# Fused scale-and-ReLU in the layer norm, and GINE edge pass rebalanced between the vector and scalar engines

A Trainium2 kernel in raw Bass, reviewed for correctness before it was run.

## The reference

~~~python
import numpy as np
import jax
import jax.numpy as jnp
def _softmax(x, axis=-1):
    return jax.nn.softmax(x, axis=axis)
def _gelu(x):
    return jax.nn.gelu(x, approximate=True)
def _silu(x):
    return jax.nn.silu(x)
def _sigmoid(x):
    return jax.nn.sigmoid(x)
def _layernorm(x, axis=-1, eps=1e-05):
    m = jnp.mean(x, axis=axis, keepdims=True)
    v = jnp.var(x, axis=axis, keepdims=True)
    return (x - m) / jnp.sqrt(v + eps)
def _scatter_add(tgt, idx, src, axis=0):
    return tgt.at[idx].add(src)
def _segment_sum(src, seg, n):
    return jax.ops.segment_sum(src, seg, n)
kernel_name = 'mk_gnn_preln_d2_gnn_r32_71ac7e'
def setup_inputs(seed: int=0):
    np.random.seed(seed)
    _w = jnp.asarray
    def _rec_inputs():
        import jax
        import jax.numpy as jnp
        _gk = jax.random.key(seed)
        x = -0.000202 + 1 * jax.random.normal(jax.random.fold_in(_gk, 1), (3125, 128), jnp.float32)
        _s = jax.random.randint(jax.random.fold_in(_gk, 2), (25000,), 0, 3125, jnp.int32)
        _d = jax.random.randint(jax.random.fold_in(_gk, 3), (25000,), 0, 3125, jnp.int32)
        _loop = jnp.arange(3125, dtype=jnp.int32)
        src = jnp.concatenate([_s, _d, _loop])
        dst = jnp.concatenate([_d, _s, _loop])
        _o = jnp.argsort(dst, stable=True)
        src = src[_o]
        dst = dst[_o]
        edge_attr_128 = 5.93493e-05 + 1.00006 * jax.random.normal(jax.random.fold_in(_gk, 11), (53125, 128), jnp.float32)
        return (x, src, dst, edge_attr_128)
    x, src, dst, edge_attr_128 = _rec_inputs()
    def _L0_gnn_setup():
        import jax, jax.numpy as jnp
        import numpy as np
        N_NODES = 50000
        def sage_conv(x, src, dst, Wl, bl, Wr, n_nodes):
            msg = x[src]
            summed = jax.ops.segment_sum(msg, dst, num_segments=n_nodes)
            ones = jnp.ones((src.shape[0], 1), dtype=x.dtype)
            cnt = jax.ops.segment_sum(ones, dst, num_segments=n_nodes)
            agg = summed / jnp.maximum(cnt, 1.0)
            return agg @ Wl.T + bl + x @ Wr.T
        key = jax.random.key(seed)
        ks = jax.random.split(key, 12)
        d = 128
        E = 25000
        x = jax.random.normal(ks[0], (N_NODES, d), dtype=jnp.float32)
        edge_index = jax.random.randint(ks[1], (2, E), 0, N_NODES, dtype=jnp.int64)
        s = 0.05
        mk = lambda k: jax.random.normal(k, (d, d), dtype=jnp.float32) * s
        return {'x': x, 'edge_index': edge_index, 'W1l': mk(ks[2]), 'b1': jnp.zeros((d,), jnp.float32), 'W1r': mk(ks[3]), 'W2l': mk(ks[4]), 'b2': jnp.zeros((d,), jnp.float32), 'W2r': mk(ks[5]), 'W3l': mk(ks[6]), 'b3': jnp.zeros((d,), jnp.float32), 'W3r': mk(ks[7])}
    _L0_gnn_all = _L0_gnn_setup()
    _L0_gnn_in = {k: v for k, v in _L0_gnn_all.items() if k in ('W1l', 'b1', 'W1r', 'W2l', 'b2', 'W2r', 'W3l', 'b3', 'W3r')}
    del _L0_gnn_all
    def _L1_gnn_setup():
        import jax, jax.numpy as jnp
        import numpy as np
        N = 50000
        E = 18750
        D = 128
        def _mlp(x, W1, b1, W2, b2):
            h = jax.nn.gelu(x @ W1 + b1, approximate=False)
            return h @ W2 + b2
        key = jax.random.key(seed)
        ks = jax.random.split(key, 12)
        s = 1.0 / np.sqrt(D)
        inp = {'x': jax.random.normal(ks[0], (N, D), dtype=jnp.float32), 'edge_index': jax.random.randint(ks[1], (2, E), 0, N, dtype=jnp.int64), 'edge_attr': jax.random.normal(ks[2], (E, D), dtype=jnp.float32), 'We1': jax.random.uniform(ks[3], (D, D), jnp.float32, -s, s), 'be1': jax.random.uniform(ks[4], (D,), jnp.float32, -s, s), 'We2': jax.random.uniform(ks[5], (D, D), jnp.float32, -s, s), 'be2': jax.random.uniform(ks[6], (D,), jnp.float32, -s, s), 'Wu1': jax.random.uniform(ks[7], (D, D), jnp.float32, -s, s), 'bu1': jax.random.uniform(ks[8], (D,), jnp.float32, -s, s), 'Wu2': jax.random.uniform(ks[9], (D, D), jnp.float32, -s, s), 'bu2': jax.random.uniform(ks[10], (D,), jnp.float32, -s, s), 'eps': jnp.zeros((1,), dtype=jnp.float32)}
        return inp
    _L1_gnn_all = _L1_gnn_setup()
    _L1_gnn_in = {k: v for k, v in _L1_gnn_all.items() if k in ('We1', 'be1', 'We2', 'be2', 'Wu1', 'bu1', 'Wu2', 'bu2', 'eps')}
    del _L1_gnn_all
    return {'x': x, 'src': src, 'dst': dst, 'edge_attr_128': edge_attr_128, 'L0_gnn_W1l': _L0_gnn_in['W1l'], 'L0_gnn_b1': _L0_gnn_in['b1'], 'L0_gnn_W1r': _L0_gnn_in['W1r'], 'L0_gnn_W2l': _L0_gnn_in['W2l'], 'L0_gnn_b2': _L0_gnn_in['b2'], 'L0_gnn_W2r': _L0_gnn_in['W2r'], 'L0_gnn_W3l': _L0_gnn_in['W3l'], 'L0_gnn_b3': _L0_gnn_in['b3'], 'L0_gnn_W3r': _L0_gnn_in['W3r'], 'L1_gnn_We1': _L1_gnn_in['We1'], 'L1_gnn_be1': _L1_gnn_in['be1'], 'L1_gnn_We2': _L1_gnn_in['We2'], 'L1_gnn_be2': _L1_gnn_in['be2'], 'L1_gnn_Wu1': _L1_gnn_in['Wu1'], 'L1_gnn_bu1': _L1_gnn_in['bu1'], 'L1_gnn_Wu2': _L1_gnn_in['Wu2'], 'L1_gnn_bu2': _L1_gnn_in['bu2'], 'L1_gnn_eps': _L1_gnn_in['eps']}
def reference(x, src, dst, edge_attr_128, L0_gnn_W1l, L0_gnn_b1, L0_gnn_W1r, L0_gnn_W2l, L0_gnn_b2, L0_gnn_W2r, L0_gnn_W3l, L0_gnn_b3, L0_gnn_W3r, L1_gnn_We1, L1_gnn_be1, L1_gnn_We2, L1_gnn_be2, L1_gnn_Wu1, L1_gnn_bu1, L1_gnn_Wu2, L1_gnn_bu2, L1_gnn_eps):
    import jax
    import jax.numpy as jnp
    def _L0_gnn_ref(x, edge_index, W1l, b1, W1r, W2l, b2, W2r, W3l, b3, W3r):
        import jax, jax.numpy as jnp
        import numpy as np
        N_NODES = 50000
        def sage_conv(x, src, dst, Wl, bl, Wr, n_nodes):
            msg = x[src]
            summed = jax.ops.segment_sum(msg, dst, num_segments=n_nodes)
            ones = jnp.ones((src.shape[0], 1), dtype=x.dtype)
            cnt = jax.ops.segment_sum(ones, dst, num_segments=n_nodes)
            agg = summed / jnp.maximum(cnt, 1.0)
            return agg @ Wl.T + bl + x @ Wr.T
        src, dst = (edge_index[0], edge_index[1])
        n = x.shape[0]
        h = jax.nn.relu(sage_conv(x, src, dst, W1l, b1, W1r, n))
        h = jax.nn.relu(sage_conv(h, src, dst, W2l, b2, W2r, n))
        return sage_conv(h, src, dst, W3l, b3, W3r, n)
    def _L1_gnn_ref(x, edge_index, edge_attr, We1, be1, We2, be2, Wu1, bu1, Wu2, bu2, eps):
        import jax, jax.numpy as jnp
        import numpy as np
        N = 50000
        E = 18750
        D = 128
        def _mlp(x, W1, b1, W2, b2):
            h = jax.nn.gelu(x @ W1 + b1, approximate=False)
            return h @ W2 + b2
        src, dst = (edge_index[0], edge_index[1])
        messages = _mlp(x[src] + edge_attr, We1, be1, We2, be2)
        aggregated = jax.ops.segment_sum(messages, dst, num_segments=x.shape[0])
        return _mlp((1.0 + eps) * x + aggregated, Wu1, bu1, Wu2, bu2)
    edge_index = jnp.stack([src, dst])
    h = jnp.maximum(_layernorm(x, axis=-1), 0.0)
    x = x + _L0_gnn_ref(h, edge_index, L0_gnn_W1l, L0_gnn_b1, L0_gnn_W1r, L0_gnn_W2l, L0_gnn_b2, L0_gnn_W2r, L0_gnn_W3l, L0_gnn_b3, L0_gnn_W3r)
    h = jnp.maximum(_layernorm(x, axis=-1), 0.0)
    x = x + _L1_gnn_ref(h, edge_index, edge_attr_128, L1_gnn_We1, L1_gnn_be1, L1_gnn_We2, L1_gnn_be2, L1_gnn_Wu1, L1_gnn_bu1, L1_gnn_Wu2, L1_gnn_bu2, L1_gnn_eps)
    return x
_drawn_inputs = setup_inputs
def setup_inputs(seed=0):
    import zlib
    import numpy as np
    out = dict(_drawn_inputs(seed))
    spreads = {'L0_gnn_b1': (0.0, 0.371), 'L0_gnn_b2': (0.0, 0.1), 'L0_gnn_b3': (0.0, 0.1)}
    factors = {'L1_gnn_bu1': 2.963}
    for name, (base, spread) in spreads.items():
        noise = np.random.default_rng([zlib.crc32(name.encode()), seed]).standard_normal(out[name].shape)
        drawn = base * np.exp(spread * noise) if base else spread * noise
        out[name] = jnp.asarray(drawn.astype(out[name].dtype))
    for name, factor in factors.items():
        out[name] = (out[name] * factor).astype(out[name].dtype)
    return out
~~~

## The kernel before

This version passed the check below.

Parts that the change does not touch are left out, as marked.

~~~python
from contextlib import ExitStack
import numpy as np
import concourse.bass as bass
from concourse import mybir
ALU = mybir.AluOpType
ACT = mybir.ActivationFunctionType
AX = mybir.AxisListType
F32 = mybir.dt.float32
BF16 = mybir.dt.bfloat16
I32 = mybir.dt.int32
F16 = mybir.dt.float16
P = 128
D = 128
BANK = 512
EPS_LN = 1e-5
class Shapes:
    def __init__(self, n_nodes, n_edges):
        self.N, self.E = n_nodes, n_edges
        self.NP = 125
        self.NB = n_nodes // self.NP
        self.EP = 125
        self.TG = 5
# ... lines 23 to 31 left out
RING = 10
SB_RING = 5
PS_RING = 2
def semaphores(nc, ctx, prefix=""):
    taken = []
    def sem(name):
        taken.append(nc.alloc_semaphore(prefix + name))
# ... lines 39 to 46 left out
def gnn_kernel(nc, t, out):
    s = Shapes(t["x"].shape[0], t["src"].shape[0])
    table = nc.dram_tensor("table", (s.N, D), F32, kind="Internal").ap()
    counts = nc.dram_tensor("counts", (s.NB, s.N), F16, kind="Internal").ap()
    lists = {n: nc.dram_tensor("list_" + n, (P, s.NT + RING), dt, kind="Internal").ap()
             for n, dt in (("src_idx", I32), ("dst_abs", F32), ("dst_rel", F32))}
    engines = (nc.sync, nc.gpsimd, nc.scalar, nc.vector, nc.tensor)
    with ExitStack() as ctx:
        k = {}
        def tensors(ctx, **shapes):
            for name, (shape, dt) in shapes.items():
                again = "_2" if name in k else ""
                k[name] = ctx.enter_context(nc.sbuf_tensor(name + again, shape, dt))
        k["ps"] = ctx.enter_context(nc.psum_tensor("ps", [P, 8 * BANK], F32))
# ... lines 61 to 64 left out
        with ExitStack() as first:
            tensors(first, x=([P, s.NB * D], F32), iota=([P, BANK], F32), iota16=([P, BANK], F16),
                    zeros=([P, BANK], BF16), src_idx=([P, s.NT + RING], I32), dst_abs=([P, s.NT], F32),
                    dst_rel=([P, s.NT], F32))
            prepare(nc, s, t, k)
            save_lists(nc, s, k, lists)
            layer_norm(nc, s, k, "ln0")
        with ExitStack() as dense:
# ... lines 73 to 88 left out
            with nc.Else():
# ... lines 90 to 92 left out
                dense_layers(nc, s, k)
        tensors(ctx, src_idx=([P, s.NT + RING], I32), dst_abs=([P, s.NT], F32), dst_rel=([P, s.NT], F32),
                iota=([P, BANK], F32), zeros=([P, BANK], BF16), cnt1=([1, s.N], F32), hT=([P, s.N], F32),
                aT=([P, s.N + s.W], F32), rcntT=([P, s.N], F32), x=([P, s.NB * D], F32),
# ... lines 97 to 99 left out
        load_second(nc, s, t, k, lists)
        def edges(kind, name):
            for first in range(0, s.CH, 4):
                n = min(4, s.CH - first)
                zero_sums(nc, s, k, n)
                edge_pass(nc, s, t, k, table, kind, (first, n), f"{name}g{first}")
                take_sums(nc, s, k, first, n)
        with nc.If(spill):
            for e in engines:
                e.nop()
            edges("count", "cnt")
            take_counts(nc, s, k)
            turn_rows(nc, s, k, table, None, "turn0")
            for layer in (1, 2, 3):
                edges("sage", f"sage{layer}")
                sage_nodes(nc, s, k, table, layer)
        with nc.Else():
# ... lines 117 to 126 left out
        with nc.Else():
            for e in engines:
                e.nop()
            edge_pass(nc, s, t, k, table, "gine", None, "ginew")
        gine_nodes(nc, s, k, out)
def prepare(nc, s, t, k):
    with ExitStack() as ctx:
        def sb(name, shape, dt=F32):
            return ctx.enter_context(nc.sbuf_tensor(name, shape, dt))
# ... lines 136 to 147 left out
        G, T = s.NG, s.TG
# ... lines 149 to 172 left out
        def _(dve):
            n = [0]
            def step(ins):
                n[0] += 1
                ins.then_inc(ev, 1)
                dve.wait_ge(ev, n[0])
            step(dve.memset(k["src_idx"][:, :], 0))
            dve.wait_ge(edges_in, 32)
            step(dve.tensor_copy(srcf[0:G, :], ed["src"][0:G, :]))
            step(dve.tensor_copy(dstf[0:G, :], ed["dst"][0:G, :]))
            step(dve.tensor_reduce(col[0:G, 0:1], dstf[0:G, :], AX.X, ALU.min))
            step(dve.tensor_reduce(col[0:G, 1:2], dstf[0:G, :], AX.X, ALU.max))
            step(dve.tensor_scalar(relf[0:G, :], dstf[0:G, :], col[0:G, 0:1], None, ALU.subtract))
            step(dve.tensor_scalar(col[0:G, 3:4], col[0:G, 1:2], col[0:G, 0:1], float(s.W), ALU.subtract, ALU.is_ge))
            dve.wait_ge(turned, 1)
            for i, (dst, m) in enumerate((("src_idx", 0), ("dst_abs", 1), ("dst_rel", 2))):
                step(dve.tensor_copy(k[dst][0:s.EP, 0:s.NT].rearrange("p (g j) -> p j g", j=T),
                                     k["ps"][0:s.EP, m * BANK:m * BANK + T * G].rearrange("p (j g) -> p j g", j=T)))
            step(dve.tensor_copy(k["starts"][0:1, :], k["ps"][0:1, 3 * BANK:3 * BANK + G]))
            step(dve.tensor_reduce(viol[0:1, :], k["ps"][0:1, 3 * BANK + G:3 * BANK + 2 * G], AX.X, ALU.max))
            step(dve.tensor_copy(k["spill"][0:1, :], viol[0:1, :]))
            dve.wait_ge(made, 1)
            step(dve.tensor_copy(k["iota"][:, :], iota_i[:, :]))
            step(dve.tensor_copy(k["iota16"][:, :], iota_i[:, :]))
            dve.wait_ge(turned, 2)
            for i, w in enumerate(raw):
                step(dve.tensor_copy(k[w][:, :], k["ps"][:, 4 * BANK + i * D:4 * BANK + (i + 1) * D]))
            step(dve.tensor_scalar(k["eps1"][:, :], k["ps"][:, 6 * BANK:6 * BANK + 1], 1.0, None, ALU.add))
        @block.tensor
        def _(pe):
            pe.wait_ge(made, 4)
            pe.wait_ge(ev, 7)
            for m, a in enumerate((srcf, dstf, relf)):
                for j in range(T):
                    pe.transpose(k["ps"][0:s.EP, m * BANK + j * G:m * BANK + (j + 1) * G],
                                 a[0:G, j:s.EP * T:T], k["ident"][0:G, 0:G])
            pe.transpose(k["ps"][0:1, 3 * BANK:3 * BANK + G], col[0:G, 0:1], k["ident"][0:G, 0:G])
            pe.transpose(k["ps"][0:1, 3 * BANK + G:3 * BANK + 2 * G], col[0:G, 3:4],
                         k["ident"][0:G, 0:G]).then_inc(turned, 1)
            pe.wait_ge(loaded, 16 * 6)
            for i, w in enumerate(raw):
                pe.transpose(k["ps"][:, 4 * BANK + i * D:4 * BANK + (i + 1) * D], raw[w][:, :], k["ident"][:, :])
            pe.wait_ge(small, 16 * 4)
            pe.matmul(k["ps"][:, 6 * BANK:6 * BANK + 1], k["ones"][0:1, :], epst[0:1, 0:1],
                      start=True, stop=True).then_inc(turned, 1)
def layer_norm(nc, s, k, name):
    with ExitStack() as ctx:
        st = ctx.enter_context(nc.sbuf_tensor(name + "_st", [P, 4, s.NB], F32))
        sq = ctx.enter_context(nc.sbuf_tensor(name + "_sq", [P, s.NB, D], F32))
        sem = semaphores(nc, ctx, name)
        dn, rt = sem("_dn"), sem("_rt")
        block = ctx.enter_context(nc.Block())
        x = k["x"][0:s.NP, :].rearrange("p (b d) -> p b d", d=D)
        h = k["hn"][0:s.NP, :].rearrange("p (b d) -> p b d", d=D)
        q = sq[0:s.NP, :, :]
        def bc(i):
            return st[0:s.NP, i, :].rearrange("p (b a) -> p b a", a=1).to_broadcast([s.NP, s.NB, D])
        @block.vector
        def _(dve):
            n = [0]
            def step(ins):
                n[0] += 1
                ins.then_inc(dn, 1)
                dve.wait_ge(dn, n[0])
            step(dve.tensor_reduce(st[0:s.NP, 0, :], x, AX.X, ALU.add))
            step(dve.tensor_scalar(st[0:s.NP, 1, :], st[0:s.NP, 0, :], 1.0 / D, None, ALU.mult))
            step(dve.tensor_tensor(h, x, bc(1), ALU.subtract))
            step(dve.tensor_tensor(q, h, h, ALU.mult))
            step(dve.tensor_reduce(st[0:s.NP, 2, :], q, AX.X, ALU.add))
            step(dve.tensor_scalar(st[0:s.NP, 3, :], st[0:s.NP, 2, :], 1.0 / D, EPS_LN, ALU.mult, ALU.add))
            dve.wait_ge(rt, 1)
            step(dve.reciprocal(st[0:s.NP, 1, :], st[0:s.NP, 0, :]))
            step(dve.tensor_tensor(q, h, bc(1), ALU.mult))
            step(dve.tensor_scalar(h, q, 0.0, None, ALU.max))
        @block.scalar
        def _(act):
            act.wait_ge(dn, 6)
            act.activation(st[0:s.NP, 0, :], st[0:s.NP, 3, :], ACT.Sqrt).then_inc(rt, 1)
def turn_rows(nc, s, k, table, weight, name):
    with ExitStack() as ctx:
        sem = semaphores(nc, ctx, name)
        turned, kept, mixed, out_ready, stored = sem("t"), sem("k"), sem("m"), sem("o"), sem("s")
        g = ctx.enter_context(nc.sbuf_tensor(name + "_g", [P, s.NB, D], F32))
        block = ctx.enter_context(nc.Block())
        per = BANK // D
        nch = -(-s.NB // per)
        @block.tensor
        def _(pe):
            for c in range(nch):
                for b in range(c * per, min(s.NB, (c + 1) * per)):
                    ins = pe.transpose(k["ps"][:, (c % 7) * BANK + (b % per) * D:(c % 7) * BANK + (b % per) * D + s.NP],
                                       k["hn"][0:s.NP, b * D:(b + 1) * D], k["ident"][0:s.NP, 0:s.NP])
                ins.then_inc(turned, 1)
            if weight:
                for b in range(s.NB):
                    if b % per == 0:
                        pe.wait_ge(kept, nch)
                        if b:
                            pe.wait_ge(out_ready, b // per)
                    o = k["ps"][0:s.NP, (7 * BANK + (b % per) * D):(7 * BANK + (b % per + 1) * D)]
                    pe.matmul(o, k["hT"][:, b * s.NP:(b + 1) * s.NP], k[weight][:, :], start=True, stop=False)
                    ins = pe.matmul(o, k["ones"][0:1, 0:s.NP], k["be1"][0:1, :], start=False, stop=True)
                    if b % per == per - 1 or b == s.NB - 1:
                        ins.then_inc(mixed, 1)
        @block.vector
        def _(dve):
            hT = k["hT"][:, :].rearrange("f (b p) -> f b p", b=s.NB)
            for c in range(nch):
                nb = min(per, s.NB - c * per)
                dve.wait_ge(turned, c + 1)
                dve.tensor_copy(hT[:, c * per:c * per + nb, :],
                                k["ps"][:, (c % 7) * BANK:(c % 7) * BANK + nb * D].rearrange(
                                    "f (b q) -> f b q", q=D)[:, :, 0:s.NP]).then_inc(kept, 1)
            if weight:
                for c in range(nch):
                    nb = min(per, s.NB - c * per)
                    dve.wait_ge(mixed, c + 1)
                    dve.tensor_copy(g[0:s.NP, c * per:c * per + nb, :],
                                    k["ps"][0:s.NP, 7 * BANK:7 * BANK + nb * D].rearrange("p (b d) -> p b d", d=D)).then_inc(out_ready, 1)
        @block.sync
        def _(sp):
            src = k["hn"][0:s.NP, :].rearrange("p (b d) -> p b d", d=D)
            if weight:
                src = g[0:s.NP, :, :]
                sp.wait_ge(out_ready, nch)
            sp.dma_start(table.rearrange("(b p) d -> p b d", p=s.NP), src).then_inc(stored, 16)
            sp.wait_ge(stored, 16)
def zero_sums(nc, s, k, n):
    with ExitStack() as ctx:
# ... lines 302 to 315 left out
def tile_loop(eng, s, step):
    n = s.NT // RING
    with eng.Fori(0, n) as i:
        for j in range(RING):
            step(i, j)
    for j in range(s.NT - n * RING):
        step(n, j)
def ahead(s, i, j, d):
    if isinstance(i, int) and i * RING + j + d >= s.NT:
        return None
    return (i, j + d) if j + d < RING else (i + 1, j + d - RING)
def edge_pass(nc, s, t, k, table, kind, chunks, name):
    windowed = chunks is None
    first, n_ch = chunks or (0, 0)
    W = s.W if windowed else sum(chunk(s, first + c) for c in range(n_ch))
    gine, sage = kind == "gine", kind == "sage"
    R, Z = SB_RING, PS_RING
    OR = R if windowed else 1
    LEAD = RING - OR
    TC = s.TG + 1
    dst = k["dst_rel"] if windowed else k["dst_abs"]
    with ExitStack() as ctx:
        def sb(n, shape, dt=F32):
            return ctx.enter_context(nc.sbuf_tensor(name + n, shape, dt))
        sem = semaphores(nc, ctx, name)
        onehot = sb("_oh", [P, OR, W])
        oh_ready, agg_done, added = sem("_oh_ready"), sem("_agg_done"), sem("_added")
        if kind != "count":
            rows = sb("_rows", [P, RING, D])
            slot_idx = sb("_idx", [P, RING], I32)
            slot_ready, started = sem("_slot_ready"), sem("_started")
            gathered = [sem(f"_gathered{j}") for j in range(RING)]
        if gine:
            ea = sb("_ea", [P, 2, s.TG * D])
            eaT = sb("_eaT", [P, R, P])
            pre = sb("_pre", [P, R, D])
            msg = sb("_msg", [P, R, D])
            ea_in = [sem(f"_ea_in{h}") for h in range(2)]
            eaT_ps, eaT_ready = sem("_eaT_ps"), sem("_eaT_ready")
            z_ready, pre_ready, msg_ready = sem("_z_ready"), sem("_pre_ready"), sem("_msg_ready")
        def z_ps(j):
            return k["ps"][0:s.EP, (6 + j % Z) * BANK:(6 + j % Z) * BANK + D]
        def t_ps(j):
            return k["ps"][:, (4 + j % Z) * BANK:(4 + j % Z) * BANK + s.EP]
        block = ctx.enter_context(nc.Block())
        if kind != "count":
            @block.gpsimd
            def _(pool):
                def step(i, j):
                    pool.wait_ge(slot_ready, i * RING + j + 1)
                    pool.sem_inc(started, 1)
                    pool.indirect_dma_start(
                        out=rows[0:s.EP, j, :], out_offset=None, in_=table,
                        in_offset=bass.IndirectOffsetOnAxis(ap=slot_idx[0:s.EP, j:j + 1], axis=0),
                    ).then_inc(gathered[j], 16)
                tile_loop(pool, s, step)
        if gine:
            @block.sync
            def _(sp):
                def load(i, h):
                    g = i * 2 + h
                    sp.wait_ge(eaT_ps, g * s.TG + 1)
                    sp.dma_start(ea[0:s.EP, h, :],
                                 t["edge_attr_128"][bass.ds(g * (s.EP * s.TG), s.EP * s.TG), :].rearrange(
                                     "(p j) d -> p (j d)", j=s.TG)).then_inc(ea_in[h], 16)
                with sp.Fori(0, s.NG // 2) as i:
                    for h in range(2):
                        load(i, h)
                load(s.NG // 2, 0)
        @block.vector
        def _(dve):
            dve.sem_inc(oh_ready, OR)
            if windowed:
                dve.memset(k["aT"][:, :], 0.0).then_inc(added, 2)
            def add_window(i, h):
                g = 2 * i + h
                base = dve.value_load(k["starts"][0:1, bass.ds(g, 1)], min_val=0, max_val=s.N - 1)
                window = k["aT"][:, bass.ds(base, s.W)]
                dve.wait_ge(agg_done, (g + 1) * s.TG + OR)
                dve.wait_ge(added, g + 2)
                dve.tensor_tensor(window, window, k["ps"][:, h * BANK:h * BANK + s.W], ALU.add).then_inc(added, 1)
            if gine:
                dve.sem_inc(pre_ready, R)
            if kind != "count":
                dve.tensor_copy(slot_idx[0:s.EP, 0:LEAD], k["src_idx"][0:s.EP, 0:LEAD]).then_inc(slot_ready, LEAD)
            def step(i, j):
                tt = i * RING + j
                dve.wait_ge(agg_done, tt + 1)
                if windowed:
                    dve.tensor_scalar(onehot[0:s.EP, j % OR, :], k["iota"][0:s.EP, 0:W], dst[0:s.EP, bass.ds(tt, 1)],
                                      None, ALU.is_equal).then_inc(oh_ready, 1)
                else:
                    for c in range(n_ch):
                        w = chunk(s, first + c)
                        ins = dve.tensor_scalar(onehot[0:s.EP, 0, c * BANK:c * BANK + w], k["iota"][0:s.EP, 0:w],
                                                float((first + c) * BANK), dst[0:s.EP, bass.ds(tt, 1)],
                                                ALU.add, ALU.is_equal)
                    ins.then_inc(oh_ready, 1)
                if kind != "count":
                    q = (j + LEAD) % RING
                    dve.tensor_copy(slot_idx[0:s.EP, q:q + 1],
                                    k["src_idx"][0:s.EP, bass.ds(tt + LEAD, 1)]).then_inc(slot_ready, 1)
                if gine:
                    dve.wait_ge(z_ready, tt + 1 + Z)
                    dve.wait_ge(gathered[j], (i + 1) * 16)
                    dve.wait_ge(msg_ready, tt + 1)
                    dve.tensor_tensor(pre[0:s.EP, j % R, :], z_ps(j), rows[0:s.EP, j, :],
                                      ALU.add).then_inc(pre_ready, 1)
                if windowed and j == s.TG + 3:
                    add_window(i, 0)
            if not windowed:
                tile_loop(dve, s, step)
            else:
                n = s.NT // RING
                with dve.Fori(0, n) as i:
                    for j in range(RING):
                        step(i, j)
                    add_window(i, 1)
                for j in range(s.NT - n * RING):
                    step(n, j)
                add_window(n, 0)
        if gine:
            @block.scalar
            def _(act):
                act.sem_inc(eaT_ready, R)
                act.sem_inc(msg_ready, R)
                def turn_out(i, j):
                    tt = i * RING + j
                    act.wait_ge(eaT_ps, tt + 1 + TC)
                    act.copy(eaT[:, j % R, 0:s.EP], t_ps(j)).then_inc(eaT_ready, 1)
                def step(i, j):
                    tt = i * RING + j
                    act.wait_ge(pre_ready, tt + 1 + R)
                    act.wait_ge(agg_done, tt + 1)
                    act.activation(msg[0:s.EP, j % R, :], pre[0:s.EP, j % R, :], ACT.Gelu).then_inc(msg_ready, 1)
                    a = ahead(s, i, j, 3)
                    if a:
                        turn_out(*a)
                for j in range(3):
                    turn_out(0, j)
                tile_loop(act, s, step)
        @block.tensor
        def _(pe):
            pe.sem_inc(agg_done, OR)
            if gine:
                pe.sem_inc(eaT_ps, TC)
                pe.sem_inc(z_ready, Z)
            def turn(i, j):
                tt = i * RING + j
                if j % s.TG == 0:
                    pe.wait_ge(ea_in[j // s.TG], (i + 1) * 16)
                pe.wait_ge(eaT_ready, tt + 1 + R - Z)
                pe.transpose(t_ps(j), ea[0:s.EP, j // s.TG, (j % s.TG) * D:(j % s.TG + 1) * D],
                             k["ident"][0:s.EP, 0:s.EP]).then_inc(eaT_ps, 1)
            def mix(i, j):
                tt = i * RING + j
                pe.wait_ge(eaT_ready, tt + 1 + R)
                pe.wait_ge(pre_ready, tt + 1 + R - Z)
                pe.matmul(z_ps(j), eaT[:, j % R, 0:s.EP], k["We1"][:, :], start=True, stop=True).then_inc(z_ready, 1)
            def step(i, j):
                tt = i * RING + j
                if gine:
                    a = ahead(s, i, j, 3)
                    if a:
                        turn(*a)
                    a = ahead(s, i, j, 2)
                    if a:
                        mix(*a)
                if windowed and j % s.TG == 0:
                    pe.wait_ge(added, 2 * i + j // s.TG + 1)
                pe.wait_ge(oh_ready, tt + 1 + OR)
                if gine:
                    pe.wait_ge(msg_ready, tt + 1 + R)
                    message = msg[0:s.EP, j % R, :]
                elif sage:
                    pe.wait_ge(gathered[j], (i + 1) * 16)
                    message = rows[0:s.EP, j, :]
                else:
                    message = k["ones"][0:s.EP, :]
                if windowed:
                    h = j // s.TG
                    ins = pe.matmul(k["ps"][:, h * BANK:h * BANK + s.W], message, onehot[0:s.EP, j % OR, :],
                                    start=j % s.TG == 0, stop=j % s.TG == s.TG - 1)
                else:
                    for c in range(n_ch):
                        w = chunk(s, first + c)
                        ins = pe.matmul(k["ps"][:, c * BANK:c * BANK + w], message,
                                        onehot[0:s.EP, j % OR, c * BANK:c * BANK + w],
                                        start=False, stop=False, skip_group_check=True)
                ins.then_inc(agg_done, 1)
            if gine:
                for j in range(3):
                    turn(0, j)
                for j in range(2):
                    mix(0, j)
            tile_loop(pe, s, step)
def take_counts(nc, s, k):
    with ExitStack() as ctx:
# ... lines 514 to 516 left out
        def _(dve):
            dve.tensor_copy(k["cnt1"][0:1, :], k["aT"][0:1, 0:s.N]).then_inc(done, 1)
            dve.wait_ge(done, 1)
            dve.tensor_scalar(k["aT"][:, 0:s.N], k["aT"][:, 0:s.N], 1.0, None, ALU.max).then_inc(done, 1)
            dve.wait_ge(done, 2)
            dve.reciprocal(k["rcntT"][:, :], k["aT"][:, 0:s.N]).then_inc(done, 1)
            dve.wait_ge(done, 3)
def sage_nodes(nc, s, k, table, layer):
    last = layer == 3
    with ExitStack() as ctx:
# ... lines 527 to 535 left out
        def _(dve):
            for c in range(s.CH):
                dve.tensor_tensor(cols("aT", c), cols("aT", c), cols("rcntT", c), ALU.mult).then_inc(mean_ready, 1)
            for q in range(nq):
                nb = min(per, s.NB - q * per)
# ... lines 541 to 566 left out
def gine_nodes(nc, s, k, out):
    with ExitStack() as ctx:
# ... lines 569 to 578 left out
        def _(dve):
            for c in range(s.CH):
                dve.wait_ge(msg_mixed, c + 1)
                dve.scalar_tensor_tensor(out=cols("rcntT", c), in0=cols("hT", c), scalar=k["eps1"][:, 0:1],
                                         in1=cols("ps", c), op0=ALU.mult, op1=ALU.add).then_inc(u_ready, 1)
            for q in range(nq):
                w = min(per, s.NB - q * per) * D
# ... lines 586 to 615 left out
def save_lists(nc, s, k, lists):
    with ExitStack() as ctx:
# ... lines 618 to 620 left out
        def _(sp):
            sp.dma_start(lists["src_idx"][:, :], k["src_idx"][:, :]).then_inc(stored, 16)
            for n in ("dst_abs", "dst_rel"):
                sp.dma_start(lists[n][0:s.EP, 0:s.NT], k[n][0:s.EP, :]).then_inc(stored, 16)
            sp.wait_ge(stored, 48)
def load_second(nc, s, t, k, lists):
    with ExitStack() as ctx:
        sem = semaphores(nc, ctx)
        loaded, made = sem("second_loaded"), sem("second_made")
        iota_i = ctx.enter_context(nc.sbuf_tensor("iota_i2", [P, BANK], I32))
        block = ctx.enter_context(nc.Block())
        @block.sync
        def _(sp):
            sp.dma_start(k["src_idx"][:, :], lists["src_idx"][:, :]).then_inc(loaded, 16)
            for n in ("dst_abs", "dst_rel"):
                sp.dma_start(k[n][0:s.EP, :], lists[n][0:s.EP, 0:s.NT]).then_inc(loaded, 16)
# ... lines 637 to 658 left out
def dense_keys(nc, s, t, k):
    main, half, tail = s.DG // 2, s.EP * s.DT, s.EP
    with ExitStack() as ctx:
        def sb(name, shape, dt=F32):
            return ctx.enter_context(nc.sbuf_tensor("dk_" + name, shape, dt))
# ... lines 664 to 686 left out
        def _(dve):
# ... lines 688 to 692 left out
            for part, groups in (("m", 2), ("t", 1)):
                src, dst, qi, q, r, fix, key = (w[n, part][:, :] for n in ("src", "dst", "qi", "q", "r", "fix", "key"))
                step(dve.tensor_copy(src, raw["src", part][:, :]))
                step(dve.tensor_copy(dst, raw["dst", part][:, :]))
                step(dve.tensor_scalar(r, src, -float(s.NP // 2), 1.0 / s.NP, ALU.add, ALU.mult))
                step(dve.tensor_copy(qi, r))
                step(dve.tensor_copy(q, qi))
                step(dve.scalar_tensor_tensor(out=r, in0=q, scalar=-float(s.NP), in1=src, op0=ALU.mult, op1=ALU.add))
                step(dve.tensor_scalar(fix, r, float(s.NP), None, ALU.is_ge))
                step(dve.tensor_tensor(q, q, fix, ALU.add))
                step(dve.scalar_tensor_tensor(out=r, in0=fix, scalar=-float(s.NP), in1=r, op0=ALU.mult, op1=ALU.add))
                step(dve.tensor_scalar(fix, r, 0.0, None, ALU.is_lt))
                step(dve.tensor_tensor(q, q, fix, ALU.subtract))
                step(dve.scalar_tensor_tensor(out=r, in0=fix, scalar=float(s.NP), in1=r, op0=ALU.mult, op1=ALU.add))
                e = ends[part]
                for h in range(groups):
                    n = half if part == "m" else tail
                    d = w["dst", part][:, h * n:(h + 1) * n]
                    step(dve.tensor_reduce(e[:, h:h + 1], d, AX.X, ALU.min))
                    step(dve.tensor_reduce(e[:, 2 + h:3 + h], d, AX.X, ALU.max))
                    kk = w["key", part][:, h * n:(h + 1) * n]
                    step(dve.tensor_scalar(kk, d, e[:, h:h + 1], float(s.NB), ALU.subtract, ALU.mult))
                    step(dve.tensor_tensor(kk, kk, w["q", part][:, h * n:(h + 1) * n], ALU.add))
            n_main.append(n_main[0])
# ... lines 717 to 726 left out
            G = s.DG
            step(dve.memset(viol[:, :, :], 0.0))
            lo, hi = row[:, 0, :], row[:, 1, :]
            step(dve.tensor_tensor(viol[:, 0, :], hi, lo, ALU.subtract))
            step(dve.tensor_scalar(viol[:, 0, :], viol[:, 0, :], float(s.DW), None, ALU.is_ge))
            step(dve.tensor_tensor(viol[:, 1, 0:G], lo[:, 1:G + 1], hi[:, 0:G], ALU.is_lt))
            step(dve.tensor_tensor(viol[:, 4, 0:G], lo[:, 1:G + 1], lo[:, 0:G], ALU.subtract))
            step(dve.tensor_scalar(steps[:, 0:G], viol[:, 4, 0:G], float(s.NB), None, ALU.mult))
            n_main.append(n_main[0])
            step(dve.tensor_copy(k["dstarts"][:, :], lo))
            step(dve.tensor_scalar(viol[:, 2, 0:G], viol[:, 4, 0:G], float(s.DW), None, ALU.is_ge))
            step(dve.tensor_tensor(viol[:, 5, 0:G - 1], lo[:, 2:G + 1], hi[:, 0:G - 1], ALU.is_le))
            step(dve.tensor_scalar(viol[:, 3, 0:1], lo[:, 0:1], 0.0, None, ALU.is_gt))
            step(dve.tensor_scalar(viol[:, 3, 1:2], lo[:, G:G + 1], float(s.N - s.DW), None, ALU.is_lt))
            step(dve.tensor_reduce(top[:, 0:1], viol[:, 0:4, :].rearrange("a b c -> a (b c)"), AX.X, ALU.max))
            step(dve.tensor_reduce(top[:, 1:2], viol[:, 5, :], AX.X, ALU.max))
            step(dve.tensor_tensor(top[:, 0:1], top[:, 0:1], top[:, 1:2], ALU.max))
            step(dve.tensor_copy(top[:, 1:2], k["spill"][:, :]))
            step(dve.tensor_tensor(top[:, 0:1], top[:, 0:1], top[:, 1:2], ALU.max))
            step(dve.tensor_copy(k["spill"][:, :], top[:, 0:1]))
            dve.wait_ge(turned, 2)
# ... lines 748 to 769 left out
def build_adjacency(nc, s, k):
    U = 4
    CREDIT = U - 1
    EVEN = s.NP + s.NP % 2
    cols = s.NB * s.DW
    G = s.DG
    with ExitStack() as ctx:
        sem = semaphores(nc, ctx, "adj_")
        keys = ctx.enter_context(nc.sbuf_tensor("key_onehot", [P, U, s.DT, cols], F16))
        lows = ctx.enter_context(nc.sbuf_tensor("low_onehot", [P, U, s.DT, P], F16))
        nexts = ctx.enter_context(nc.sbuf_tensor("next_onehot", [P, U, s.DT, s.NB], F16))
        iota_i = ctx.enter_context(nc.sbuf_tensor("iota_i3", [P, BANK], I32))
        iota = ctx.enter_context(nc.sbuf_tensor("iota_16", [P, BANK], F16))
# ... lines 783 to 803 left out
        def _(dve):
            def group(i, gg):
                g = U * i + gg
                dve.wait_ge(summed, g + 1)
                for j in range(tiles(g)):
                    tt = g * s.DT + j
                    dve.tensor_scalar(keys[0:s.EP, gg, j, :], iota[0:s.EP, 0:cols], k["key"][0:s.EP, bass.ds(tt, 1)],
                                      None, ALU.is_equal)
                    ins = dve.tensor_scalar(lows[0:s.EP, gg, j, 0:EVEN], iota[0:s.EP, 0:EVEN],
                                            k["low"][0:s.EP, bass.ds(tt, 1)], None, ALU.is_equal)
                if not (isinstance(g, int) and g == 0):
                    wide = [s.EP, s.DT, s.NB]
                    ins = dve.tensor_tensor(
                        nexts[0:s.EP, gg, :, :],
                        iota[0:s.EP, 0:s.NB].rearrange("p (a b) -> p a b", a=1).to_broadcast(wide),
                        k["next_key"][0:s.EP, bass.ds((g - 1) * s.DT, s.DT)].rearrange(
                            "p (j a) -> p j a", a=1).to_broadcast(wide), ALU.is_equal)
                ins.then_inc(onehots, 1)
# ... lines 822 to 842 left out
        def _(act):
            act.sem_inc(kept, U)
            def group(i, gg):
                g = U * i + gg
                start = act.value_load(k["dstarts"][0:1, bass.ds(g, 1)], min_val=0, max_val=s.N - 1)
                act.wait_ge(summed, g + 1 + CREDIT)
                act.wait_ge(kept, g + U)
                act.copy(k["adj"][:, :, bass.ds(start, s.DW)],
                         k["ps"][:, bank(gg):bank(gg) + cols].rearrange("p (w b) -> p b w", b=s.NB)).then_inc(kept, 1)
            group_loop(act, group)
def dense_counts(nc, s, k, counts):
    with ExitStack() as ctx:
        sem = semaphores(nc, ctx, "dc_")
        c16 = ctx.enter_context(nc.sbuf_tensor("c16", [s.NB, s.N], F16))
        one16 = ctx.enter_context(nc.sbuf_tensor("one16", [s.NB, 1], F16))
# ... lines 858 to 865 left out
        def _(dve):
            dve.memset(one16[:, :], 1.0).then_inc(made, 1)
            dve.wait_ge(done, 1)
            dve.tensor_scalar(k["rcnt"][0:s.NP, :], k["ps"][0:s.NP, 0:s.NB], 1.0, None, ALU.max).then_inc(made, 1)
            dve.wait_ge(made, 2)
            dve.reciprocal(k["rcnt"][0:s.NP, :], k["rcnt"][0:s.NP, :])
# ... lines 872 to 879 left out
def count_row(nc, s, k, counts):
    with ExitStack() as ctx:
        sem = semaphores(nc, ctx, "cr_")
        c16 = ctx.enter_context(nc.sbuf_tensor("c16r", [s.NB, s.N], F16))
        one16 = ctx.enter_context(nc.sbuf_tensor("one16r", [s.NB, 1], F16))
# ... lines 885 to 903 left out
def dense_layers(nc, s, k):
    per = BANK // D
    NQ = -(-s.NB // per)
    L = 3
    with ExitStack() as ctx:
        def sb(name, shape, dt=F32):
            return ctx.enter_context(nc.sbuf_tensor(name, shape, dt))
# ... lines 911 to 921 left out
        D_BANK, O_BANK, T_BANK, R_BANK = (0, 1), 2, 3, 4
# ... lines 923 to 991 left out
        def _(act):
            def turned(l, q):
# ... lines 994 to 997 left out
                if n:
                    act.wait_ge(r_ready, n)
                act.copy(turn[:, 0:blocks(q) * s.NP], ps[:, T_BANK * BANK:T_BANK * BANK + blocks(q) * s.NP]
                         ).then_inc(hT_kept, 1)
            def split_high(l, q):
                if l:
                    act.wait_ge(summed, l * NQ)
                    act.wait_ge(h_ready, (l - 1) * NQ + q + 1)
                act.copy(part(0, q), rows(k["hn"], q)).then_inc(high, 1)
            for q in range(NQ):
                split_high(0, q)
                turned(0, q)
            for l in range(1, L + 1):
                for q in range(NQ):
# ... lines 1012 to 1014 left out
                    if l == L and q:
                        act.wait_ge(o_ready, n)
                    act.copy(turn[:, 0:blocks(q) * s.NP],
                             ps[:, D_BANK[n % 2] * BANK:D_BANK[n % 2] * BANK + blocks(q) * s.NP]).then_inc(agg_kept, 1)
                    if l < L:
# ... lines 1020 to 1026 left out
        def _(dve):
# ... lines 1028 to 1038 left out
            for q in range(NQ):
                split_rest(0, q)
                keep_root(0, q)
            count = [0]
            for l in range(1, L + 1):
                for q in range(NQ):
# ... lines 1045 to 1051 left out
                    for j in range(blocks(q)):
                        b = q * per + j
                        ins = dve.scalar_tensor_tensor(
                            out=k["hn"][0:s.NP, b * D:(b + 1) * D],
                            in0=ps[0:s.NP, O_BANK * BANK + j * D:O_BANK * BANK + (j + 1) * D],
                            scalar=k["rcnt"][0:s.NP, b:b + 1], in1=root[0:s.NP, b * D:(b + 1) * D],
                            op0=ALU.mult, op1=ALU.add)
                    if l == L:
                        ins.then_inc(h_ready, 1)
                        continue
                    ins.then_inc(scaled, 1)
                    count[0] += 1
                    dve.wait_ge(scaled, count[0])
                    dve.tensor_scalar(rows(k["hn"], q), rows(k["hn"], q), 0.0, None, ALU.max).then_inc(h_ready, 1)
                    if ends:
                        for c in range(2, NQ - 1):
# ... lines 1068 to 1080 left out
INPUTS = ("x", "src", "dst", "edge_attr_128", "L0_gnn_W1l", "L0_gnn_b1", "L0_gnn_W1r", "L0_gnn_W2l", "L0_gnn_b2",
          "L0_gnn_W2r", "L0_gnn_W3l", "L0_gnn_b3", "L0_gnn_W3r", "L1_gnn_We1", "L1_gnn_be1", "L1_gnn_We2",
          "L1_gnn_be2", "L1_gnn_Wu1", "L1_gnn_bu1", "L1_gnn_Wu2", "L1_gnn_bu2", "L1_gnn_eps")
def kernel(**inputs):
# ... lines 1085 to 1088 left out
    for name in INPUTS:
        a = np.ascontiguousarray(inputs[name])
        arrays["in_" + name] = a
        t[name] = nc.dram_tensor("in_" + name, a.shape, mybir.dt.from_np(a.dtype), kind="ExternalInput").ap()
    out = nc.dram_tensor("out", inputs["x"].shape, F32, kind="ExternalOutput").ap()
# ... lines 1094 to 1097 left out
~~~

## The change

The change takes work off the vector engine. In `layer_norm` the multiply by the reciprocal deviation and the ReLU become one in-place `scalar_tensor_tensor`, which is valid because the reciprocal is positive. In the GINE `edge_pass` the scalar engine now stages the gather indices in `slot_idx`, while the SAGE pass keeps that job on the vector engine. The vector engine's wait on `msg_ready` is dropped because its earlier wait on `agg_done` already covers it.

~~~diff
--- before.py
+++ after.py
@@ -241,10 +241,9 @@
             step(dve.tensor_reduce(st[0:s.NP, 2, :], q, AX.X, ALU.add))
             step(dve.tensor_scalar(st[0:s.NP, 3, :], st[0:s.NP, 2, :], 1.0 / D, EPS_LN, ALU.mult, ALU.add))
             dve.wait_ge(rt, 1)
             step(dve.reciprocal(st[0:s.NP, 1, :], st[0:s.NP, 0, :]))
-            step(dve.tensor_tensor(q, h, bc(1), ALU.mult))
-            step(dve.tensor_scalar(h, q, 0.0, None, ALU.max))
+            step(dve.scalar_tensor_tensor(out=h, in0=h, scalar=0.0, in1=bc(1), op0=ALU.max, op1=ALU.mult))
         @block.scalar
         def _(act):
             act.wait_ge(dn, 6)
             act.activation(st[0:s.NP, 0, :], st[0:s.NP, 3, :], ACT.Sqrt).then_inc(rt, 1)
@@ -395,9 +394,9 @@
                 dve.wait_ge(added, g + 2)
                 dve.tensor_tensor(window, window, k["ps"][:, h * BANK:h * BANK + s.W], ALU.add).then_inc(added, 1)
             if gine:
                 dve.sem_inc(pre_ready, R)
-            if kind != "count":
+            if sage:
                 dve.tensor_copy(slot_idx[0:s.EP, 0:LEAD], k["src_idx"][0:s.EP, 0:LEAD]).then_inc(slot_ready, LEAD)
             def step(i, j):
                 tt = i * RING + j
                 dve.wait_ge(agg_done, tt + 1)
@@ -410,16 +409,15 @@
                         ins = dve.tensor_scalar(onehot[0:s.EP, 0, c * BANK:c * BANK + w], k["iota"][0:s.EP, 0:w],
                                                 float((first + c) * BANK), dst[0:s.EP, bass.ds(tt, 1)],
                                                 ALU.add, ALU.is_equal)
                     ins.then_inc(oh_ready, 1)
-                if kind != "count":
+                if sage:
                     q = (j + LEAD) % RING
                     dve.tensor_copy(slot_idx[0:s.EP, q:q + 1],
                                     k["src_idx"][0:s.EP, bass.ds(tt + LEAD, 1)]).then_inc(slot_ready, 1)
                 if gine:
                     dve.wait_ge(z_ready, tt + 1 + Z)
                     dve.wait_ge(gathered[j], (i + 1) * 16)
-                    dve.wait_ge(msg_ready, tt + 1)
                     dve.tensor_tensor(pre[0:s.EP, j % R, :], z_ps(j), rows[0:s.EP, j, :],
                                       ALU.add).then_inc(pre_ready, 1)
                 if windowed and j == s.TG + 3:
                     add_window(i, 0)
@@ -444,14 +442,18 @@
                     act.wait_ge(eaT_ps, tt + 1 + TC)
                     act.copy(eaT[:, j % R, 0:s.EP], t_ps(j)).then_inc(eaT_ready, 1)
                 def step(i, j):
                     tt = i * RING + j
+                    act.wait_ge(agg_done, tt + 1)
+                    q = (j + LEAD) % RING
+                    act.copy(slot_idx[0:s.EP, q:q + 1],
+                             k["src_idx"][0:s.EP, bass.ds(tt + LEAD, 1)]).then_inc(slot_ready, 1)
                     act.wait_ge(pre_ready, tt + 1 + R)
-                    act.wait_ge(agg_done, tt + 1)
                     act.activation(msg[0:s.EP, j % R, :], pre[0:s.EP, j % R, :], ACT.Gelu).then_inc(msg_ready, 1)
                     a = ahead(s, i, j, 3)
                     if a:
                         turn_out(*a)
+                act.copy(slot_idx[0:s.EP, 0:LEAD], k["src_idx"][0:s.EP, 0:LEAD]).then_inc(slot_ready, LEAD)
                 for j in range(3):
                     turn_out(0, j)
                 tile_loop(act, s, step)
         @block.tensor
~~~

## The check

The check is the build for the chip, then a run in the instruction-level simulator with its race detector on. The run must end, and the outputs must be finite and agree with the reference within bounds. The ways it can end:

A. it passes
B. a data race: two accesses to the same memory (SBUF, PSUM or DRAM) that nothing orders, a PSUM bank conflict among them
C. a semaphore race: a wait that different increments can meet, or an increment or clear that is not ordered with a wait and can change what the wait sees
D. deadlock or hang: instructions wait on each other for ever, whether the build finds the cycle, the simulator stops, or the run times out
E. NaN or inf turns up in an output or on the way
F. wrong values: finite, but they differ from the reference by more than the check allows
G. a read of memory that was never written or still holds another tile's data, or an access out of bounds
H. the build refuses the kernel: no space, an operand or instruction that the hardware rules do not allow, or a check of the builder such as low-precision accumulation
I. the chip stops the program with an error

## The review, before the run

Sizes: NT = 425, RING = 10, R = 5, Z = 2. The windowed GINE pass has OR = 5 and LEAD = 5. The spill form has OR = 1 and LEAD = 9. `tile_loop` makes 42 trips of ten steps, then a tail of five.

**`slot_idx` reuse (least trusted place).** At step tt the scalar engine writes slot `(j + LEAD) % RING`, for tile tt+LEAD. With LEAD = 5 that slot was last read by the gather of tile tt-5.
- The guard is `act.wait_ge(agg_done, tt + 1)`. It now stands before the copy, and that order matters.
- `agg_done` starts at OR = 5, so the wait means tiles 0..tt-5 have been aggregated.
- The matmul of tile tt-5 waited on `msg_ready`, the Gelu on `pre_ready`, and the vector add on `gathered[j]`. The gather has therefore finished reading its indices.
- With OR = 1 and LEAD = 9 the overwritten slot belongs to tile tt-1, and the wait covers tiles through tt-1.

**`rows[j]` and `gathered[j]` reuse.** The gather of tile tt+10 needs `slot_ready >= tt+11`. In the windowed pass step tt+5 supplies that, after aggregation of tile tt. The vector read of `rows[j]` precedes that aggregation through `pre_ready`, `msg_ready` and `agg_done`. The next increment of `gathered[j]` is likewise ordered after the vector wait of the previous round.

**`slot_ready` counts.** There is one LEAD increment and then one per step, all from the scalar engine in GINE and all from the vector engine in SAGE. At Pool trip tt the value needed is tt+1. The first five trips are met by the initial copy, and trip tt by step tt-5. No second engine increments it. The surplus after the last tile existed before too.

**Dropped `msg_ready` wait.** It protected `pre[j % R]`, last read by the Gelu of tile tt-5. The remaining `dve.wait_ge(agg_done, tt + 1)` implies the matmul of tile tt-5, which waited for `msg_ready >= (tt-5)+1+5 = tt+1`. That is exactly the removed condition. In the spill form it is stronger.

**Deadlock.** Scalar step tt needs aggregation of tile tt-OR and `pre` of tile tt, and then the transpose of tt+3.
- PE at step tt issues `turn(tt+3)` and `mix(tt+2)` before aggregating tt. `mix(tt+2)` needs `pre(tt)` and `turn_out(tt+2)`, and the latter ran in scalar step tt-1.
- `pre(tt)` needs the gather of tt, whose index was staged at scalar step tt-5 (tt-9 in the spill form), and `z(tt)`, issued at PE step tt-2.
- Every edge points backwards. The old scalar step also waited on both `agg_done` and `pre_ready`.
- The initial index copy precedes the first `turn_out`, so gathers start freely.
- `add_window` waits are unchanged.

**Index copy on the scalar engine.** The Trainium skill's "ScalarE: Activation LUTs" gives fp32 internal compute. Node indices stay below 3125 and are exact. The read reaches column 424+9 = 433 at most, inside `s.NT + RING` = 435. `src_idx` is zeroed before the lists are saved and is reloaded in full.

**Layer norm.** The new result is `max(h, 0) * rstd`, equal to `max(h * rstd, 0)` because `rstd` is the reciprocal of a positive square root. `EPS_LN` keeps it finite.
- `out` and `in0` are the same addresses, and `step` orders the instruction after the reciprocal.
- `bc(1)` needs two free dimensions, one with step 0; the old `tensor_tensor` used the same operand. Immediate scalars in this instruction already appear in `dense_keys`.
- All SBUF operands start at partition 0. The scalar engine still waits at `dn` 6, before the shortened part.

**PSUM.** No bank access is added. `t_ps` in banks 4–5 stays guarded by `eaT_ready`. `z_ps` in banks 6–7 stays guarded by `pre_ready`.

**`eaT` reuse.** The copy for tile tt+5 runs in scalar step tt+2, after `pre(tt+2)`, so `mix(tt)` has finished.

Remaining doubt: the builder's acceptance of an int32 scalar copy and of a broadcast operand in `scalar_tensor_tensor`, and whether the race detector follows long transitive chains. The earlier version already relied on such chains for `rows` and `eaT`.

Chances: A 0.90, B 0.03, C 0.01, D 0.02, E 0.005, F 0.01, G 0.005, H 0.015, I 0.005.

Forecast: A.

## The result

The version passed the check.

## An earlier try

An earlier version of this change failed with a semaphore race:

~~~text
SemaphoreRace: Activation (I-10084) increments semaphore 103:ginew_slot_ready from 5 to 6 and is not ordered after Pool (I-9701)'s wait for it >= 1, which can be met by DVE (I-9839) (incremented it to 5) and also by this update: on hardware the wait may pass after either.
~~~

From that version to this one:

~~~diff
--- before.py
+++ after.py
@@ -389,19 +389,19 @@
             def add_window(i, h):
                 g = 2 * i + h
                 base = dve.value_load(k["starts"][0:1, bass.ds(g, 1)], min_val=0, max_val=s.N - 1)
                 window = k["aT"][:, bass.ds(base, s.W)]
                 dve.wait_ge(agg_done, (g + 1) * s.TG + OR)
                 dve.wait_ge(added, g + 2)
                 dve.tensor_tensor(window, window, k["ps"][:, h * BANK:h * BANK + s.W], ALU.add).then_inc(added, 1)
             if gine:
                 dve.sem_inc(pre_ready, R)
-            if kind != "count":
+            if sage:
                 dve.tensor_copy(slot_idx[0:s.EP, 0:LEAD], k["src_idx"][0:s.EP, 0:LEAD]).then_inc(slot_ready, LEAD)
             def step(i, j):
                 tt = i * RING + j
                 dve.wait_ge(agg_done, tt + 1)
                 if windowed:
                     dve.tensor_scalar(onehot[0:s.EP, j % OR, :], k["iota"][0:s.EP, 0:W], dst[0:s.EP, bass.ds(tt, 1)],
                                       None, ALU.is_equal).then_inc(oh_ready, 1)
                 else:
                     for c in range(n_ch):
@@ -446,18 +446,19 @@
                     act.wait_ge(agg_done, tt + 1)
                     q = (j + LEAD) % RING
                     act.copy(slot_idx[0:s.EP, q:q + 1],
                              k["src_idx"][0:s.EP, bass.ds(tt + LEAD, 1)]).then_inc(slot_ready, 1)
                     act.wait_ge(pre_ready, tt + 1 + R)
                     act.activation(msg[0:s.EP, j % R, :], pre[0:s.EP, j % R, :], ACT.Gelu).then_inc(msg_ready, 1)
                     a = ahead(s, i, j, 3)
                     if a:
                         turn_out(*a)
+                act.copy(slot_idx[0:s.EP, 0:LEAD], k["src_idx"][0:s.EP, 0:LEAD]).then_inc(slot_ready, LEAD)
                 for j in range(3):
                     turn_out(0, j)
                 tile_loop(act, s, step)
         @block.tensor
         def _(pe):
             pe.sem_inc(agg_done, OR)
             if gine:
                 pe.sem_inc(eaT_ps, TC)
                 pe.sem_inc(z_ready, Z)
~~~

## Which parts matter

Each of these was run through the same check:

- the change without its part at lines 421 to 421 (from `dve.wait_ge(msg_ready, tt + 1)`) of the kernel before: passed the check
- the change without its part at lines 448 to 449 (from `act.wait_ge(pre_ready, tt + 1 + R)`) of the kernel before: deadlocked ("DeadlockException: Deadlock detected! / simulate(): machine quiescent with 10 timeline(s) still parked — deadlock: /   core 0 I-10017: parked on SemWait { wait: SyncWait { sync_type: semaphore, id: 120, ant_name: Some("ginew_pre_ready"), wait_mode: sem_ge_reg, wait_value: None, wait_reg: Some("Activation_tmp_9981") }, receive_overhead_ns: 4 }")
- the change without its part at lines 454 to 454 (from `for j in range(3):`) of the kernel before: read memory that it had not written, or went out of bounds ("RuntimeError: Attempt to read data for sbuf tensor ginew_idx (id: 149) accessed memory that's potentially conflicting with /   - turn3_g (line 254, ")

## Why

The riskiest place is `slot_ready`, whose producer in the GINE pass moves from the vector engine to the scalar engine. The scalar engine now makes the first increment, `act.copy(slot_idx[0:s.EP, 0:LEAD], ...).then_inc(slot_ready, LEAD)`, and every later one, the copy in `step`. The vector engine's copies are under `if sage:`. With one engine incrementing in program order, a count of tt+1 can only mean that the index of tile tt is staged.

The earlier try decides this. It kept the first copy on the vector engine. Scalar step 0 waits for `agg_done >= 1`, which the starting credit of 5 already meets. Its increment could therefore arrive before the vector engine's 5, and the Pool's wait for 1 would pass with columns 0 to 4 unstaged. The race detector names exactly that pair: DVE to 5, Activation from 5 to 6, Pool's wait for 1.

Two runs with a part left out show that both scalar copies are needed.

- Without the prologue copy, step 0's increment still releases Pool trip 0. That trip reads column 0 of `slot_idx`, which nobody wrote. The tool reports a read of `ginew_idx` conflicting with `turn3_g`.
- Without the part in `step`, `slot_ready` stays at 5. In code order, the gather of tile 5 waits for 6 before it is issued. Vector step 5 waits for `gathered[5]` before its add, and scalar step 5 waits for `pre_ready` 11 before its Gelu. The count stays at 10. The run deadlocked with a timeline parked on `ginew_pre_ready`, which fits.

That second run does not test the new order of the two waits, because it also took the copy away.

Index and row reuse: at step tt the copy overwrites the slot of tile tt-5 (OR = 5, LEAD = 5). `act.wait_ge(agg_done, tt + 1)` means that tiles 0 to tt-5 are aggregated. Behind each lie its Gelu, its vector add and the add's wait on `gathered[j]`. The gather has finished with its index, and the add has finished with `rows`, which the newly released gather will overwrite. The scalar engine's wait for `pre_ready` in step tt-1 gives the same guarantee a second time.

The dropped `msg_ready` wait protected `pre[j % R]`, last read by the Gelu of tile tt-5. `dve.wait_ge(agg_done, tt + 1)` implies the matmul of tile tt-5, which itself waited for `msg_ready >= tt + 1`. The change passed both with and without that removal, which agrees with this. The `agg_done` wait covers the removed one as long as OR does not exceed R. By reading, `dve.wait_ge(z_ready, tt + 1 + Z)` covers it as well: `mix` of tile tt stands behind the aggregation of tile tt-3 in the tensor engine's program, and that aggregation waited for the Gelu of tile tt-3.

Layer norm: `op0=ALU.max` with 0.0, then `op1=ALU.mult` with `bc(1)`, gives `max(h, 0) * rstd`. This equals the old result because `rstd` is positive. Swapping the two operations would give `max(0 * h, rstd)` (not run). `out` and `in0` are the same elements, and `step` orders the instruction after the reciprocal. The scalar engine's wait for `dn` 6 lies before the shortened part.

Not settled: no run isolates the layer norm edit. Of the edge passes the messages name only the windowed `ginew`, which stands in the `Else` arm of `nc.If(spill)`, so the spill form of GINE and the SAGE pass were not executed. For those only the counting by hand stands.

## On a chip

The pass leaves open whether an int32-to-int32 copy on the chip's scalar engine returns the exact index. The Trainium skill's "ScalarE: Activation LUTs" gives fp32 internal compute, which holds indices below 3125 exactly, but nothing shown measures such a copy.

## The review in hindsight

The forecast was right. The deciding step was the count for `slot_ready`: "all from the scalar engine in GINE and all from the vector engine in SAGE", with "No second engine increments it." That is the very point on which the earlier try failed. The reading of the dropped wait, "That is exactly the removed condition", agrees with the pass of the version that dropped the wait; the run that kept it passed as well.

There is one real flaw. On `act.wait_ge(agg_done, tt + 1)` standing before the copy, the review says "and that order matters". For `slot_idx` it does not: in step tt-1 the scalar engine already waited for `pre_ready` of tile tt-1, and by then the vector engine had waited for every gather up to that tile. The order is harmless but not needed to keep the buffer safe (by reading, not run).

The label of least trust went to `slot_idx` reuse, while the earlier try and the two failing runs all turned on who stages the indices and increments `slot_ready`.

## What to carry to other kernels

When the producer of a counting semaphore moves to another engine, move the prologue increment along with the ones in the loop. If two engines add to one count and nothing orders their increments, a wait that either can meet can be met by the wrong one, and the consumer can then read slots nobody has staged. Before a wait is dropped, name the wait that remains and follow it with the real credits to the same access; the run with that wait kept and the run with it dropped should both pass.
